# A change to a kernel

A Trainium2 kernel in raw Bass. Each change is traced through the code before it is run; then its result is given, and at the end why.

## The inputs

From the reference program:

~~~python
kernel_name = 'mk_flamingo_gated_d1_seqx_r4_1289a8'
~~~

The reference program's inputs, by name, type and shape:

~~~text
x: float32 [32, 128, 256]
ctx_1024: float32 [32, 128, 256]
g_xattn: float32 [1]
g_ffn: float32 [1]
L0_xattn_w: float32 [1, 1, 256]
L0_xattn_u: float32 [1, 1, 256]
L0_ffn_clip_x: float32 [1]
L0_ffn_clip_down: float32 [1]
L0_ffn_w_gate: float32 [704, 256]
L0_ffn_w_up: float32 [704, 256]
L0_ffn_w_down: float32 [256, 704]
~~~

## The kernel

This version passes the check below. Parts that the changes do not touch are left out, as marked.

~~~python
from contextlib import ExitStack
import concourse.bass as bass
from concourse import mybir
ALU = mybir.AluOpType
ACT = mybir.ActivationFunctionType
AX = mybir.AxisListType
F32 = mybir.dt.float32
BF16 = mybir.dt.bfloat16
I8 = mybir.dt.int8
P = 128
QMAX = 127.0
EPS = 1e-5
def wait(engine, semaphore, value):
    if isinstance(value, int) and value <= 0:
        return
    engine.wait_ge(semaphore, value)
def gated_rwkv_ffn(nc, x, ctx_kv, g_xattn, g_ffn, w, u, clip_x, clip_down, w_gate, w_up, w_down, out):
    SEQS, T, C = x.shape
    I = w_gate.shape[0]
    CH = C // P
    GS = 4
    GROUPS = SEQS // GS
    UNIT = GS * T
    GC = GS * C
    TOK = SEQS * T
    KI = I // P
    IR = I - KI * P
    KA = KI + 1
    BT = 1024
    BLOCKS = TOK // BT
    HB = KI * BT + BT // 2
    BS = BT // T
    SCW = UNIT + 2
    assert T == P and IR == P // 2 and UNIT == 512 and CH == 2 and GROUPS >= 5
    with ExitStack() as stack:
        def sb(name, shape, dt=F32):
            return stack.enter_context(nc.sbuf_tensor(name, shape, dt))
        def sem(name):
# ... lines 39 to 45 stand in the diff
        w_scale = sb("w_scale", [P, 2, KA])
        ident = sb("ident", [P, P])
        ident_b = sb("ident_b", [P, P], BF16)
        ones = sb("ones", [P, P])
        small = sb("small", [P, 64])
        peaks = sb("peaks", [P, GROUPS])
# ... lines 52 to 57 stand in the diff
            at[0] += cols
            assert at[0] <= BLOCKS * HB
            return hidden[:, at[0] - cols:at[0]]
        ctx_all = part(SEQS * C)
        ek = part(2 * UNIT).rearrange("p (s n) -> p s n", s=2)
        pk = part(2 * UNIT).rearrange("p (s n) -> p s n", s=2)
# ... lines 64 to 68 left out
        lnd = part(UNIT)
        rden = part(2 * UNIT).rearrange("p (s n) -> p s n", s=2)
        late = silu_out[:, :, :].rearrange("p s n -> p (s n)")
        mixed = late[:, 0:2 * UNIT].rearrange("p (s n) -> p s n", s=2)
        z = late[:, 2 * UNIT:2 * UNIT + GC]
        z_flat = z_t[:, :, :].rearrange("p h n -> p (h n)")
        W3 = 3 * KA * C
        w_nat = ctx_all[:, 0:W3].rearrange("p (m n) -> p m n", m=3)
        w_intb = ctx_all[:, W3:W3 + W3 // 2].bitcast(BF16).rearrange("p (m n) -> p m n", m=3)
# ... lines 78 to 88 stand in the diff
        wu_raw = small[:, 16:20]
        e_wu = small[:, 20:24]
        down_scale = small[:, 24:26]
        down_inv = small[:, 26:28]
        top_row = small[:, 28:29]
        w_inv = sb("w_inv", [P, 2, KA])
        down_diag = sb("down_diag", [P, CH, P])
        peak_diag = sb("peak_diag", [P, P])
        mix_scale = sb("mix_scale", [P, 2, KA])
        bn1 = sb("bn1", [P, GS, 6])
        mv1 = sb("mv1", [P, GS, 2])
        ve1 = sb("ve1", [P, GS])
        rs1 = sb("rs1", [P, GS])
        nr1 = sb("nr1", [P, GS])
        mr1 = sb("mr1", [P, GS])
        bn2 = sb("bn2", [P, GS, 6])
        mv2 = sb("mv2", [P, GS, 2])
        ve2 = sb("ve2", [P, GS])
        rs2 = sb("rs2", [P, GS])
        consts = sb("consts", [P, 3, GS])
        zero_tile = sb("zero_tile", [P, 2, GS + 1])
        zeros = zero_tile[:, :, :]
        s = {n: sem(n) for n in (
            "w_in", "small_in", "ctx_in", "x_in", "ones_set", "ident_set", "mask_set", "tanh_done", "ewu_done",
            "decay_set", "w_peak", "w_rec", "w_quant", "w_cast", "w_turned", "w_stored", "prep",
            "ek_done", "pk_done", "ekT", "pkT", "cur_e", "cur_p", "scan_e", "scan_p", "zero_e", "zero_p",
            "sum_e", "sum_p", "den_done", "ln_done", "rden_done", "mixed_done", "x1_done",
# ... lines 116 to 122 stand in the diff
        x_v = x.rearrange("b t c -> t b c")
        ctx_v = ctx_kv.rearrange("b t c -> t b c")
# ... lines 125 to 137 stand in the diff
        @block.sync
        def _(sp):
            for name, src in (("g_x", g_xattn), ("g_f", g_ffn), ("clx", clip_x), ("cld", clip_down)):
                sp.dma_start(S[name], src.rearrange("(a b) -> a b", a=1).broadcast_to([P, 1])).then_inc(s["small_in"], 16)
            with nc.allow_non_contiguous_dma("256 values, once"):
                sp.dma_start(wu_raw[:, 0:2], w.rearrange("a b (h c) -> c (a b h)", h=CH)).then_inc(s["small_in"], 16)
                sp.dma_start(wu_raw[:, 2:4], u.rearrange("a b (h c) -> c (a b h)", h=CH)).then_inc(s["small_in"], 16)
            def load(g):
                sp.dma_start(seqs(ctx_all, g * GS, GS), ctx_v[:, bass.ds(g * GS, GS), :]).then_inc(s["ctx_in"], 16)
                sp.dma_start(seqs(x_all, g * GS, GS), x_v[:, bass.ds(g * GS, GS), :]).then_inc(s["x_in"], 16)
            load(0)
            with sp.Fori(1, GROUPS) as g:
# ... lines 150 to 153 left out
            for m, src in ((0, w_gate), (1, w_up)):
                rows = w_nat[:, m, :].rearrange("p (k c) -> p k c", c=C)
                sp.dma_start(rows[:, 0:KI, :], src[0:KI * P, :].rearrange("(k p) c -> p k c", p=P)).then_inc(s["w_in"], 16)
                for half in range(2):
                    sp.dma_start(rows[half * IR:(half + 1) * IR, KI, :], src[KI * P:I, :]).then_inc(s["w_in"], 16)
            down = w_nat[:, 2, :].rearrange("p (h i) -> p h i", h=CH)
            sp.dma_start(down[:, :, 0:I], w_down.rearrange("(h p) i -> p h i", p=P)).then_inc(s["w_in"], 16)
            sp.dma_start(down[:, :, I:KA * P],
                         w_down.rearrange("(h p) i -> p h i", p=P)[:, :, KI * P:I]).then_inc(s["w_in"], 16)
            with sp.Fori(0, BLOCKS) as b:
                for half in range(4):
                    sp.wait_ge(s["sum_done"], 4 * b + half + 1)
                    sp.dma_start(out_v[:, bass.ds(b * BS + 2 * half, 2), :],
                                 seqs(x_all, b * BS + 2 * half, 2)).then_inc(s["out_done"], 16)
            sp.wait_ge(s["out_done"], 16 * 4 * BLOCKS)
        @block.gpsimd
        def _(pool):
            nc.gpsimd.memset(ones[:, :], 1.0).then_inc(s["ones_set"], 1)
# ... lines 172 to 175 left out
            nc.gpsimd.affine_select(out=ident[:, :], in_=ones[:, :], compare_op=ALU.is_equal, fill=0.0, base=0,
                                    pattern=[[-1, P]], channel_multiplier=1).then_inc(s["ident_set"], 1)
            pool.wait_ge(s["ident_set"], 1)
            nc.gpsimd.tensor_copy(ident_b[:, :], ident[:, :]).then_inc(s["ident_set"], 1)
# ... lines 180 to 183 left out
            def product(g, h):
                if not ok(g):
# ... lines 186 to 189 left out
                nc.gpsimd.tensor_tensor(pk[:, h, :].rearrange("p (b c) -> p b c", c=P),
                                        ek[:, h, :].rearrange("p (b c) -> p b c", c=P),
                                        seqs(ctx_all, g * GS, GS)[:, :, h * P:(h + 1) * P],
                                        ALU.mult).then_inc(s["pk_done"], 1)
            def zero(g, h, q, done, signal):
                if not ok(g):
# ... lines 196 to 198 left out
            def residual(g, h):
                if not ok(g):
# ... lines 201 to 207 left out
            def rstd1(g):
                if not ok(g):
                    return
                wait(pool, s["mv1_done"], g + 1)
                nc.gpsimd.tensor_scalar(ve1[:, :], mv1[:, :, 1], 1.0, EPS, ALU.mult, ALU.add).then_inc(s["ve1_done"], 1)
# ... lines 213 to 216 left out
                nc.gpsimd.tensor_tensor(nr1[:, :], rs1[:, :], consts[:, 2, :], ALU.mult)
                nc.gpsimd.tensor_tensor(mr1[:, :], rs1[:, :], mv1[:, :, 0], ALU.mult).then_inc(s["sc1_done"], 1)
            def rstd2(g):
                if not ok(g):
                    return
                wait(pool, s["mv2_done"], g + 1)
                nc.gpsimd.tensor_scalar(ve2[:, :], mv2[:, :, 1], 1.0, EPS, ALU.mult, ALU.add).then_inc(s["ve2_done"], 1)
# ... lines 224 to 230 left out
            def step(g):
                for h in range(2):
                    wait(pool, s["ctx_in"], 16 * g + 32) if ok(g + 1) and ok(g) else None
                    residual(g - 1, h)
                    zero(g, h, 0, s["scan_e"], s["zero_e"])
                    product(g + 1, h) if ok(g) else None
                    zero(g, h, 2, s["scan_p"], s["zero_p"])
# ... lines 238 to 243 stand in the diff
                    nc.gpsimd.tensor_tensor(xs, xs, ffn[:, i % 2, :], ALU.add).then_inc(s["sum_done"], 1)
        @block.scalar
        def _(act):
            act.wait_ge(s["small_in"], 96)
            nc.scalar.activation(S["tanh_x"], S["g_x"], ACT.Tanh).then_inc(s["tanh_done"], 1)
            nc.scalar.activation(S["tanh_f"], S["g_f"], ACT.Tanh).then_inc(s["tanh_done"], 1)
            nc.scalar.activation(S["sgx"], S["clx"], ACT.Exp, scale=-1.0).then_inc(s["tanh_done"], 1)
            nc.scalar.activation(S["sgd"], S["cld"], ACT.Exp, scale=-1.0).then_inc(s["tanh_done"], 1)
            nc.scalar.activation(e_wu, wu_raw, ACT.Exp).then_inc(s["ewu_done"], 1)
            def exp_k(g, h):
                if not ok(g):
# ... lines 255 to 262 left out
            def current(g, h):
                if not ok(g):
                    return
                n = 2 * g + h
                for q, ready, freed, signal in ((0, s["ekT"], s["sum_e"], s["cur_e"]),
# ... lines 268 to 270 left out
                    nc.scalar.activation(cur[:, h, q, :], ps[:, 2 * h + q, :], ACT.Copy,
                                         scale=e_wu[:, 2 + h:3 + h]).then_inc(signal, 1)
            def exp_z(g):
                if not ok(g):
# ... lines 275 to 278 left out
                for i in range(GS):
                    last = nc.scalar.activation(ez[:, i * C:(i + 1) * C], xs[:, i, :], ACT.Exp,
                                                scale=nr1[:, i:i + 1], bias=mr1[:, i:i + 1])
                last.then_inc(s["ez_done"], 1)
            def reciprocal(g, h):
                if not ok(g):
                    return
                n = 2 * g + h
                wait(act, s["den_done"], n + 1)
                wait(act, s["rden_done"], n)
                nc.scalar.activation(lnd, den[:, h, :], ACT.Ln).then_inc(s["ln_done"], 1)
                wait(act, s["ln_done"], n + 1)
                wait(act, s["mixed_done"], n - 1)
                nc.scalar.activation(rden[:, h, :], lnd, ACT.Exp, scale=-1.0).then_inc(s["rden_done"], 1)
            def keep_z(g):
                if not ok(g):
# ... lines 295 to 346 stand in the diff
            def link(ins):
                prep[0] += 1
                ins.then_inc(s["prep"], 1)
                dve.wait_ge(s["prep"], prep[0])
            dve.wait_ge(s["tanh_done"], 4)
            for n in ("sgx", "sgd"):
                link(nc.vector.tensor_scalar(S[n], S[n], 1.0, None, ALU.add))
                link(nc.vector.reciprocal(S[n], S[n]))
            dve.wait_ge(s["mask_set"], 3)
            dve.wait_ge(s["ident_set"], 2)
            dve.wait_ge(s["ewu_done"], 1)
            for h in range(CH):
                d = decay[:, h, :, :]
# ... lines 360 to 385 stand in the diff
                if not ok(g):
                    return
                wait(dve, s["x_in"], 16 * g + 16)
                wait(dve, s["mv1_done"], g)
                xs = seqs(x_all, g * GS, GS)
                for i in range(GS):
                    last = nc.vector.bn_stats(bn1[:, i, :], xs[:, i, :])
                last.then_inc(s["bn1_done"], 1)
                wait(dve, s["bn1_done"], g + 1)
                wait(dve, s["sc1_done"], g)
            def join1(g):
                if not ok(g):
                    return
                for i in range(GS):
                    last = nc.vector.bn_aggr(mv1[:, i, :], bn1[:, i, :])
                last.then_inc(s["mv1_done"], 1)
            def stats2(g):
                if not ok(g):
                    return
                wait(dve, s["x1_done"], 2 * g + 2)
                wait(dve, s["mv2_done"], g)
                xs = seqs(x_all, g * GS, GS)
                for i in range(GS):
                    last = nc.vector.bn_stats(bn2[:, i, :], xs[:, i, :])
                last.then_inc(s["bn2_done"], 1)
                wait(dve, s["bn2_done"], g + 1)
                wait(dve, s["z_done"], g)
                wait(dve, s["rs2_done"], g)
            def join2(g):
                if not ok(g):
                    return
                for i in range(GS):
                    last = nc.vector.bn_aggr(mv2[:, i, :], bn2[:, i, :])
                last.then_inc(s["mv2_done"], 1)
            def scan(g, h, q, ready, read, freed, signal):
                if not ok(g):
# ... lines 422 to 426 left out
                src = ps[:, 2 * h + q, :]
                nc.vector.tensor_tensor_scan(scans[:, h, 2 * q, 1:UNIT + 1], decay[:, h, 0, :], src, 0.0,
                                             ALU.mult, ALU.add)
                nc.vector.tensor_tensor_scan(scans[:, h, 2 * q + 1, 0:UNIT][:, ::-1], decay[:, h, 1, ::-1],
                                             src[:, ::-1], 0.0, ALU.mult, ALU.add).then_inc(signal, 1)
            def denominator(g, h):
                if not ok(g):
                    return
                n = 2 * g + h
                wait(dve, s["sum_e"], n + 1)
                wait(dve, s["ez_done"], g + 1)
                wait(dve, s["ln_done"], n - 1)
                nc.vector.scalar_tensor_tensor(den[:, h, :].rearrange("p (b c) -> p b c", c=P),
                                               ez.rearrange("p (b c) -> p b c", c=C)[:, :, h * P:(h + 1) * P], 1.0,
                                               ps[:, 4, :].rearrange("p (b c) -> p b c", c=P),
                                               ALU.add, ALU.mult).then_inc(s["den_done"], 1)
            def mix(g, h):
                if not ok(g):
                    return
                n = 2 * g + h
                wait(dve, s["sum_p"], n + 1)
                wait(dve, s["rden_done"], n + 1)
                wait(dve, s["x1_done"], n - 1)
                nc.vector.scalar_tensor_tensor(mixed[:, h, :], ps[:, 5, :], S["tanh_x"], rden[:, h, :],
                                               ALU.mult, ALU.mult).then_inc(s["mixed_done"], 1)
            def normalise(g):
                if not ok(g):
                    return
                wait(dve, s["rs2_done"], g + 1)
                wait(dve, s["zT"], g)
                wait(dve, s["peak_done"], g)
                xs = seqs(x_all, g * GS, GS)
                for i in range(GS):
                    last = nc.vector.tensor_scalar(z[:, i * C:(i + 1) * C], xs[:, i, :], mv2[:, i, 0:1],
                                                   rs2[:, i:i + 1], ALU.subtract, ALU.mult)
                last.then_inc(s["z_done"], 1)
                wait(dve, s["z_done"], g + 1)
                nc.vector.tensor_reduce(peaks[:, bass.ds(g, 1)], z, AX.X, ALU.max,
                                        apply_absolute_value=True).then_inc(s["peak_done"], 1)
# ... lines 466 to 554 stand in the diff
            def turn_in(g, h):
                if not ok(g):
                    return
                n = 2 * g + h
                for q, tile, ready, signal, cur_done, scanned in (
                        (0, ek, s["ek_done"], s["ekT"], s["cur_e"], s["scan_e"]),
# ... lines 561 to 564 left out
                    for i in range(GS):
                        last = nc.tensor.transpose(ps[:, 2 * h + q, i * T:(i + 1) * T],
                                                   tile[:, h, i * P:(i + 1) * P], ident[:, :])
                    last.then_inc(signal, 1)
            def turn_out(g, h, q, zeroed, cur_done, used, signal):
                if not ok(g):
# ... lines 571 to 575 left out
                for i in range(GS):
                    dst = ps[:, 4 + q, i * P:(i + 1) * P]
                    nc.tensor.matmul(dst, cur[:, h, q, i * T:(i + 1) * T], ident[:, :],
                                     start=True, stop=False, is_transpose=True)
                    nc.tensor.matmul(dst, scans[:, h, 2 * q, i * T:(i + 1) * T], ident[:, :],
                                     start=False, stop=False, is_transpose=True)
                    last = nc.tensor.matmul(dst, scans[:, h, 2 * q + 1, i * T + 1:(i + 1) * T + 1], ident[:, :],
                                            start=False, stop=True, is_transpose=True)
                last.then_inc(signal, 1)
# ... lines 585 to 588 left out
            def turn_z(g):
                if not ok(g):
                    return
                wait(pe, s["z_done"], g + 1)
                wait(pe, s["z_kept"], g)
                for h in range(CH):
                    for i in range(GS):
                        last = nc.tensor.transpose(ps[:, 6 + h, i * T:(i + 1) * T],
# ... lines 597 to 603 stand in the diff
                    sum_e(g, h)
# ... lines 605 to 680 stand in the diff
        'L0_ffn_w_gate', 'L0_ffn_w_up', 'L0_ffn_w_down']
def kernel(**inputs):
    import numpy as _np
    import concourse.bacc as _bacc
    from concourse import mybir as _mybir
    from concourse.bass_utils import run_bass_kernel_spmd as _run
# ... lines 687 to 696 left out
~~~

## The check

Each version is built for the chip and then run in the instruction-level simulator with its race detector on. The run must end, and the outputs must be finite and agree with the reference within bounds. A version can fail by a data race, a semaphore race, a deadlock, NaN or inf, wrong values, a read of memory that it has not written, or a refusal by the build. The simulator fills memory that was never written with NaN and refuses most reads of bytes that still belong to an earlier tile.

## Change 1, to the kernel above

~~~diff
--- before.py
+++ after.py
@@ -39,7 +39,7 @@
             return stack.enter_context(nc.semaphore(name))
         x_all = sb("x_all", [P, SEQS * C])
         z_t = sb("z_t", [P, CH, TOK])
-        xq = sb("xq", [P, 2, CH, BT], BF16)
+        xq = sb("xq", [P, 2, 2, CH, 512], BF16)
         wgT = sb("wgT", [P, CH, KA * P], BF16)
         wuT = sb("wuT", [P, CH, KA * P], BF16)
         wdT = sb("wdT", [P, KA, C], BF16)
@@ -52,6 +52,7 @@
         h_peaks = sb("h_peaks", [P, BLOCKS * KA])
         down_row = sb("down_row", [P, C])
         silu_out = sb("silu_out", [P, 2, BT])
+        up_out = sb("up_out", [P, BT])
         hidden = sb("hidden", [P, BLOCKS * HB])
         at = [0]
         def part(cols):
@@ -78,11 +79,13 @@
         w_int = ctx_all[:, W3 + W3 // 2:W3 + W3 // 2 + W3 // 4].bitcast(I8).rearrange("p (m n) -> p m n", m=3)
         W_GROUPS = -(-W3 // GC)
         assert W3 + W3 // 2 + W3 // 4 <= SEQS * C
-        x8 = sb("x8", [P, CH, BT], I8)
+        x8 = sb("x8", [P, 2, CH, 512], I8)
         hq = z_flat[:, 0:HB].bitcast(BF16).rearrange("p (s n) -> p s n", s=2)
         ffn = z_flat[:, HB:HB + 2 * 512].rearrange("p (s n) -> p s n", s=2)
         h8 = sb("h8", [P, 2, HB], I8)
         ps = stack.enter_context(nc.psum_tensor("ps", [P, 8, 512], F32))
+        EVEN = (KA + 1) // 2
+        ODD = KA // 2
         names = ["g_x", "g_f", "clx", "cld", "tanh_x", "tanh_f", "sgx", "sgd", "s_x", "inv_x", "s_h", "inv_h",
                  "top", "out_scale"]
         S = {n: small[:, i:i + 1] for i, n in enumerate(names)}
@@ -116,7 +119,7 @@
             "bn1_done", "mv1_done", "ve1_done", "rs1_done", "sc1_done", "ez_done",
             "bn2_done", "mv2_done", "ve2_done", "rs2_done", "z_done", "zT", "z_kept", "peak_done",
             "top_done", "topT", "top_row_done", "diag_done", "top_all", "scale_x", "x8_done", "xq_done", "gate_up",
-            "silu_done", "h_done", "hpeak_done",
+            "silu_done", "up_kept", "h_even", "h_odd", "hpeak_done",
             "h_top", "h_topT", "h_top_row", "h_diag", "h_top_all", "scale_h", "row_done", "row_ps",
             "h8_done", "hq_done", "down_done", "ffn_done", "sum_done", "out_done")}
         block = stack.enter_context(nc.Block())
@@ -125,13 +128,13 @@
         out_v = out.rearrange("b t c -> t b c")
         def ok(g):
             return not isinstance(g, int) or 0 <= g < GROUPS
-        def iterate(engine, step, last_skew, ahead):
+        def iterate(engine, step, last_skew, ahead, stop=None):
             first, end = last_skew, GROUPS - ahead
             for g in range(first):
                 step(g)
             with engine.Fori(first, end) as g:
                 step(g)
-            for g in range(end, GROUPS + last_skew):
+            for g in range(end, stop or GROUPS + last_skew):
                 step(g)
         def seqs(tile, first, n):
             return tile[:, bass.ds(first * C, n * C)].rearrange("p (b c) -> p b c", c=C)
@@ -238,6 +241,12 @@
                     rstd2(g - 2) if h == 0 else (rstd1(g + 1) if ok(g) else None)
             iterate(pool, step, 3, 1)
             with pool.Fori(0, BLOCKS) as b:
+                for k in range(0, KA, 2):
+                    pool.wait_ge(s["silu_done"], KA * b + k + 1)
+                    pool.wait_ge(s["up_kept"], EVEN * (b + 1) + k // 2 + 1)
+                    nc.gpsimd.tensor_tensor(hidden[:, bass.ds(b * HB + k * BT, BT)], silu_out[:, 0, :], up_out[:, :],
+                                            ALU.mult).then_inc(s["h_even"], 1)
+            with pool.Fori(0, BLOCKS) as b:
                 for i in range(4):
                     pool.wait_ge(s["ffn_done"], 4 * b + i + 1)
                     xs = x_all[:, bass.ds(b * BS * C + i * 2 * C, 2 * C)]
@@ -295,52 +304,77 @@
                     return
                 wait(act, s["zT"], g + 1)
                 nc.scalar.activation(z_t[:, :, bass.ds(g * UNIT, UNIT)], ps[:, 6:8, :], ACT.Copy).then_inc(s["z_kept"], 1)
+            def quantise_weights(m):
+                act.wait_ge(s["w_rec"], m + 1)
+                cols, parts = (C, KA) if m < 2 else (KA * P, CH)
+                inverse = w_inv[:, m, :] if m < 2 else down_inv
+                for i in range(parts):
+                    last = nc.scalar.activation(w_int[:, m, i * cols:(i + 1) * cols], w_nat[:, m, i * cols:(i + 1) * cols],
+                                                ACT.Copy, scale=inverse[:, i:i + 1])
+                last.then_inc(s["w_quant"], 1)
+                act.wait_ge(s["w_quant"], m + 1)
+                nc.scalar.activation(w_intb[:, m, :], w_int[:, m, :], ACT.Copy).then_inc(s["w_cast"], 1)
+            def keep_weights(m):
+                for h in range(CH):
+                    act.wait_ge(s["w_turned"], CH * m + h + 1)
+                    bank = ps[:, (2 * m + h) % 4, 0:KA * P // 2].bitcast(BF16)
+                    if m < 2:
+                        last = nc.scalar.activation((wgT, wuT)[m][:, h, :], bank, ACT.Copy)
+                    else:
+                        last = nc.scalar.activation(wdT[:, :, h * P:(h + 1) * P], bank.rearrange("p (k n) -> p k n", n=P),
+                                                    ACT.Copy)
+                    last.then_inc(s["w_stored"], 1)
             exp_k(0, 0)
             exp_k(0, 1)
             current(0, 0)
             def step(g):
+                if isinstance(g, int) and g == GROUPS + 1:
+                    nc.scalar.preload_act_table(ACT.Silu)
+                    for m in range(2):
+                        quantise_weights(m)
+                    for m in range(2):
+                        keep_weights(m)
+                if isinstance(g, int) and g == GROUPS + 2:
+                    quantise_weights(2)
                 for h in range(2):
                     exp_k(g + 1, h) if ok(g) else None
                     reciprocal(g - 1, 1) if h == 0 else reciprocal(g, 0)
                     current(g, 1) if h == 0 else (current(g + 1, 0) if ok(g) else None)
                     exp_z(g) if h == 0 else keep_z(g - 3)
             iterate(act, step, 3, 1)
-            for m in range(3):
-                act.wait_ge(s["w_quant"], m + 1)
-                nc.scalar.activation(w_intb[:, m, :], w_int[:, m, :], ACT.Copy).then_inc(s["w_cast"], 1)
-            for m, dst in ((0, wgT), (1, wuT)):
-                for h in range(CH):
-                    act.wait_ge(s["w_turned"], 2 * m + h + 1)
-                    nc.scalar.activation(dst[:, h, :], ps[:, 2 * m + h, 0:KA * P // 2].bitcast(BF16),
-                                         ACT.Copy).then_inc(s["w_stored"], 1)
-            for h in range(CH):
-                act.wait_ge(s["w_turned"], 5 + h)
-                nc.scalar.activation(wdT[:, :, h * P:(h + 1) * P],
-                                     ps[:, 4 + h, 0:KA * P // 2].bitcast(BF16).rearrange("p (k n) -> p k n", n=P),
-                                     ACT.Copy).then_inc(s["w_stored"], 1)
             def cast_x(b, sl):
-                act.wait_ge(s["x8_done"], b + 1)
-                wait(act, s["gate_up"], KA * (b - 1))
-                nc.scalar.activation(xq[:, sl, :, :], x8[:, :, :], ACT.Copy).then_inc(s["xq_done"], 1)
+                for j in range(2):
+                    act.wait_ge(s["x8_done"], 2 * b + j + 1)
+                    wait(act, s["gate_up"], KA * (b - 1))
+                    nc.scalar.activation(xq[:, sl, j, :, :], x8[:, j, :, :], ACT.Copy).then_inc(s["xq_done"], 1)
             cast_x(0, 0)
             for b in range(BLOCKS):
                 for k in range(KA):
                     if k == 2 and b + 1 < BLOCKS:
                         cast_x(b + 1, (b + 1) % 2)
                     cols = BT if k < KI else BT // 2
-                    n = KA * b + k
-                    act.wait_ge(s["gate_up"], n + 1)
+                    banks = [ps[:, 4 * (k % 2) + 2 * m:4 * (k % 2) + 2 * m + 2, :].rearrange("p a n -> p (a n)")[:, 0:cols]
+                             for m in range(2)]
+                    act.wait_ge(s["gate_up"], KA * b + k + 1)
+                    if b == 0 and k == 0:
+                        act.wait_ge(s["scale_x"], 1)
+                    if k % 2 == 0:
+                        wait(act, s["h_even"], EVEN * b + k // 2)
+                    else:
+                        wait(act, s["h_odd"], ODD * (b + 1) + k // 2)
+                    nc.scalar.activation(silu_out[:, k % 2, 0:cols], banks[0],
+                                         ACT.Silu, scale=mix_scale[:, 0, k:k + 1]).then_inc(s["silu_done"], 1)
+                    if k % 2 == 0:
+                        nc.scalar.activation(up_out[:, :], banks[1], ACT.Copy,
+                                             scale=mix_scale[:, 1, k:k + 1]).then_inc(s["up_kept"], 1)
+            keep_weights(2)
+            for b in range(BLOCKS):
+                for k in range(KA):
+                    act.wait_ge(s["h8_done"], KA * b + k + 1)
                     if k == 0:
-                        act.wait_ge(s["scale_x"], 1)
-                    act.wait_ge(s["h_done"], n + 1)
-                    nc.scalar.activation(silu_out[:, k % 2, 0:cols],
-                                         ps[:, 4 * (k % 2):4 * (k % 2) + 2, :].rearrange("p a n -> p (a n)")[:, 0:cols],
-                                         ACT.Silu, scale=mix_scale[:, 0, k:k + 1]).then_inc(s["silu_done"], 1)
-            with act.Fori(0, BLOCKS // 2) as bb:
-                for sl in range(2):
-                    act.wait_ge(s["h8_done"], 2 * bb + sl + 1)
-                    act.wait_ge(s["down_done"], 8 * bb + 4 * sl + 1)
-                    nc.scalar.activation(hq[:, sl, :], h8[:, sl, :], ACT.Copy).then_inc(s["hq_done"], 1)
+                        wait(act, s["down_done"], 4 * (b - 1))
+                    cols = slice(k * BT, min((k + 1) * BT, HB))
+                    nc.scalar.activation(hq[:, b % 2, cols], h8[:, b % 2, cols], ACT.Copy).then_inc(s["hq_done"], 1)
         @block.vector
         def _(dve):
             prep = [0]
@@ -360,26 +394,15 @@
                 link(nc.vector.tensor_scalar(d, d, e_wu[:, h:h + 1], None, ALU.mult))
             rows = [w_nat[:, m, :].rearrange("p (k c) -> p k c", c=C) for m in range(2)]
             down = w_nat[:, 2, :].rearrange("p (h i) -> p h i", h=CH)
-            def weight_scales():
+            def weight_scales(m):
                 dve.wait_ge(s["w_in"], 128)
-                for m in range(2):
-                    link(nc.vector.tensor_reduce(w_scale[:, m, :], rows[m], AX.X, ALU.max, apply_absolute_value=True))
-                link(nc.vector.tensor_scalar(w_scale[:, :, :], w_scale[:, :, :], 1.0 / QMAX, None, ALU.mult))
-                link(nc.vector.reciprocal(w_inv[:, :, :], w_scale[:, :, :]))
-            def quantise_gate_up():
-                for m in range(2):
-                    for k in range(KA):
-                        last = nc.vector.tensor_scalar(w_int[:, m, k * C:(k + 1) * C], rows[m][:, k, :],
-                                                       w_inv[:, m, k:k + 1], None, ALU.mult)
-                    last.then_inc(s["w_quant"], 1)
-            def quantise_down():
+                link(nc.vector.tensor_reduce(w_scale[:, m, :], rows[m], AX.X, ALU.max, apply_absolute_value=True))
+                link(nc.vector.tensor_scalar(w_scale[:, m, :], w_scale[:, m, :], 1.0 / QMAX, None, ALU.mult))
+                nc.vector.reciprocal(w_inv[:, m, :], w_scale[:, m, :]).then_inc(s["w_rec"], 1)
+            def down_scales():
                 link(nc.vector.tensor_reduce(down_scale, down, AX.X, ALU.max, apply_absolute_value=True))
                 link(nc.vector.tensor_scalar(down_scale, down_scale, 1.0 / QMAX, None, ALU.mult))
-                link(nc.vector.reciprocal(down_inv, down_scale))
-                for h in range(CH):
-                    last = nc.vector.tensor_scalar(w_int[:, 2, h * KA * P:(h + 1) * KA * P], down[:, h, :],
-                                                   down_inv[:, h:h + 1], None, ALU.mult)
-                last.then_inc(s["w_quant"], 1)
+                nc.vector.reciprocal(down_inv, down_scale).then_inc(s["w_rec"], 1)
                 for h in range(CH):
                     link(nc.vector.tensor_scalar(down_diag[:, h, :], ident[:, :], down_scale[:, h:h + 1], None, ALU.mult))
             def stats1(g):
@@ -466,89 +489,107 @@
             stats1(0)
             join1(0)
             def step(g):
-                last_steps = isinstance(g, int) and g >= GROUPS
                 for h in range(2):
                     scan(g, h, 0, s["ekT"], s["cur_e"], s["sum_e"], s["scan_e"])
                     denominator(g - 1, 1) if h == 0 else denominator(g, 0)
-                    if h == 0:
-                        stats2(g - 2)
-                    else:
-                        stats1(g + 1) if ok(g) else None
+                    stats2(g - 2) if h == 0 else (stats1(g + 1) if ok(g) else None)
                     scan(g, h, 1, s["pkT"], s["cur_p"], s["sum_p"], s["scan_p"])
-                    if last_steps and (g, h) == (GROUPS, 0):
-                        weight_scales()
-                    if last_steps and (g, h) == (GROUPS, 1):
-                        quantise_gate_up()
-                    if last_steps and (g, h) == (GROUPS + 1, 0):
-                        quantise_down()
-                    if h == 0:
-                        join2(g - 2)
-                    else:
-                        join1(g + 1) if ok(g) else None
+                    join2(g - 2) if h == 0 else (join1(g + 1) if ok(g) else None)
                     mix(g - 1, 1) if h == 0 else mix(g, 0)
                 normalise(g - 2)
-            iterate(dve, step, 3, 1)
+            iterate(dve, step, 3, 1, GROUPS)
+            last_g = GROUPS - 1
+            denominator(last_g, 1)
+            stats2(last_g - 1)
+            weight_scales(0)
+            join2(last_g - 1)
+            mix(last_g, 1)
+            weight_scales(1)
+            stats2(last_g)
+            normalise(last_g - 1)
+            join2(last_g)
+            down_scales()
+            normalise(last_g)
             def global_peak(tile, count, names_, quotient, scale, inverse):
                 done, turned, row, diag, every, ready = names_
                 nc.vector.tensor_reduce(S["top"], tile, AX.X, ALU.max, apply_absolute_value=True).then_inc(s[done], 1)
                 dve.wait_ge(s[turned], 1)
-                nc.vector.tensor_reduce(top_row[0:1, :], ps[0:1, 6, 0:P], AX.X, ALU.max).then_inc(s[row], 1)
+                nc.vector.tensor_reduce(top_row[0:1, :], ps[0:1, 4, 0:P], AX.X, ALU.max).then_inc(s[row], 1)
                 dve.wait_ge(s[every], 1)
-                link(nc.vector.tensor_scalar(scale, ps[:, 7, 0:1], quotient, 1.0 / QMAX, ALU.mult, ALU.mult))
+                link(nc.vector.tensor_scalar(scale, ps[:, 5, 0:1], quotient, 1.0 / QMAX, ALU.mult, ALU.mult))
                 link(nc.vector.reciprocal(inverse, scale))
             dve.wait_ge(s["peak_done"], GROUPS)
             global_peak(peaks[:, :], GROUPS, ("top_done", "topT", "top_row_done", None, "top_all", None),
                         S["sgx"], S["s_x"], S["inv_x"])
             nc.vector.tensor_scalar(mix_scale[:, :, :], w_scale[:, :, :], S["s_x"], None, ALU.mult).then_inc(s["scale_x"], 1)
             dve.wait_ge(s["scale_x"], 1)
-            nc.vector.sem_inc(s["h_done"], 2)
+            nc.vector.sem_inc(s["h_odd"], ODD)
             def quantise_x(b):
                 dve.wait_ge(s["z_kept"], GROUPS)
-                nc.vector.tensor_scalar(x8[:, :, :], z_t[:, :, bass.ds(b * BT, BT)], S["inv_x"], None,
-                                        ALU.mult).then_inc(s["x8_done"], 1)
+                for j in range(2):
+                    nc.vector.tensor_scalar(x8[:, j, :, :], z_t[:, :, bass.ds(b * BT + j * 512, 512)], S["inv_x"], None,
+                                            ALU.mult).then_inc(s["x8_done"], 1)
             quantise_x(0)
-            def hidden_block(b, more):
-                for k in range(KA):
-                    cols = BT if k < KI else BT // 2
-                    n = KA * b + k
-                    tile = hidden[:, bass.ds(b * HB + k * BT, cols)]
-                    dve.wait_ge(s["silu_done"], n + 1)
-                    nc.vector.scalar_tensor_tensor(
-                        tile, ps[:, 4 * (k % 2) + 2:4 * (k % 2) + 4, :].rearrange("p a n -> p (a n)")[:, 0:cols],
-                        mix_scale[:, 1, k:k + 1], silu_out[:, k % 2, 0:cols], ALU.mult, ALU.mult).then_inc(s["h_done"], 1)
-                    if k == 1 and more:
-                        dve.wait_ge(s["xq_done"], b + 1)
-                        quantise_x(b + 1)
-                    dve.wait_ge(s["h_done"], n + 3)
-                    nc.vector.tensor_reduce(h_peaks[:, bass.ds(n, 1)], tile, AX.X, ALU.max,
-                                            apply_absolute_value=True).then_inc(s["hpeak_done"], 1)
-            with dve.Fori(0, BLOCKS - 1) as b:
-                hidden_block(b, True)
-            hidden_block(BLOCKS - 1, False)
+            def multiply(b, k):
+                cols = BT if k < KI else BT // 2
+                dve.wait_ge(s["silu_done"], KA * b + k + 1)
+                nc.vector.scalar_tensor_tensor(
+                    hidden[:, bass.ds(b * HB + k * BT, cols)],
+                    ps[:, 6:8, :].rearrange("p a n -> p (a n)")[:, 0:cols],
+                    mix_scale[:, 1, k:k + 1], silu_out[:, 1, 0:cols], ALU.mult, ALU.mult).then_inc(s["h_odd"], 1)
+            def peak(b, k):
+                cols = BT if k < KI else BT // 2
+                if k % 2:
+                    dve.wait_ge(s["h_odd"], ODD * (b + 1) + k // 2 + 1)
+                else:
+                    dve.wait_ge(s["h_even"], EVEN * b + k // 2 + 1)
+                nc.vector.tensor_reduce(h_peaks[:, bass.ds(KA * b + k, 1)], hidden[:, bass.ds(b * HB + k * BT, cols)],
+                                        AX.X, ALU.max, apply_absolute_value=True).then_inc(s["hpeak_done"], 1)
+            def hidden_block(b, first, last):
+                if not last:
+                    dve.wait_ge(s["xq_done"], 2 * b + 2)
+                    quantise_x(b + 1)
+                multiply(b, 1)
+                if not first:
+                    peak(b - 1, 4)
+                peak(b, 1)
+                peak(b, 0)
+                multiply(b, 3)
+                peak(b, 3)
+                multiply(b, 5)
+                peak(b, 2)
+                peak(b, 5)
+            hidden_block(0, True, False)
+            with dve.Fori(1, BLOCKS - 1) as b:
+                hidden_block(b, False, False)
+            hidden_block(BLOCKS - 1, False, True)
+            peak(BLOCKS - 1, 4)
             dve.wait_ge(s["hpeak_done"], BLOCKS * KA)
             global_peak(h_peaks[:, :], KA, ("h_top", "h_topT", "h_top_row", None, "h_top_all", None),
                         S["sgd"], S["s_h"], S["inv_h"])
             link(nc.vector.tensor_tensor(S["out_scale"], S["s_h"], S["tanh_f"], ALU.mult))
             dve.wait_ge(s["row_ps"], 1)
             link(nc.vector.tensor_scalar(down_row[:, :], ps[:, 2, 0:C], S["out_scale"], None, ALU.mult))
-            def quantise_h(b, sl):
-                nc.vector.tensor_scalar(h8[:, sl, :], hidden[:, bass.ds(b * HB, HB)], S["inv_h"], None,
-                                        ALU.mult).then_inc(s["h8_done"], 1)
-            quantise_h(0, 0)
-            def scale_out(b, sl, more):
+            def quantise_h(b, k):
+                cols = BT if k < KI else BT // 2
+                if k == 0:
+                    wait(dve, s["hq_done"], KA * (b - 1))
+                nc.vector.tensor_scalar(h8[:, b % 2, k * BT:k * BT + cols], hidden[:, b * HB + k * BT:b * HB + k * BT + cols],
+                                        S["inv_h"], None, ALU.mult).then_inc(s["h8_done"], 1)
+            for k in range(KA):
+                quantise_h(0, k)
+            for b in range(BLOCKS):
+                if b + 1 < BLOCKS:
+                    for k in range(KA):
+                        quantise_h(b + 1, k)
                 for i in range(4):
                     n = 4 * b + i
-                    if i == 1 and more:
-                        quantise_h(b + 1, 1 - sl)
-                    dve.wait_ge(s["down_done"], 4 * b + i + 6)
+                    dve.wait_ge(s["down_done"], n + 1)
                     wait(dve, s["sum_done"], n - 1)
-                    bank = ps[:, 4 + i % 4, :]
                     for j in range(2):
-                        last = nc.vector.tensor_tensor(ffn[:, i % 2, j * C:(j + 1) * C], bank[:, j * C:(j + 1) * C],
+                        last = nc.vector.tensor_tensor(ffn[:, i % 2, j * C:(j + 1) * C], ps[:, 4 + i, j * C:(j + 1) * C],
                                                        down_row[:, :], ALU.mult)
                     last.then_inc(s["ffn_done"], 1)
-            for b in range(BLOCKS):
-                scale_out(b, b % 2, b < BLOCKS - 1)
         @block.tensor
         def _(pe):
             pe.wait_ge(s["ident_set"], 2)
@@ -597,7 +638,18 @@
                                                    z[:, i * C + h * P:i * C + (h + 1) * P], ident[:, :])
                 last.then_inc(s["zT"], 1)
             turn_in(0, 0)
+            def turn_weights(m):
+                pe.wait_ge(s["w_cast"], m + 1)
+                for h in range(CH):
+                    bank = ps[:, (2 * m + h) % 4, 0:KA * P // 2].bitcast(BF16)
+                    for k in range(KA):
+                        at_ = k * C + h * P if m < 2 else (h * KA + k) * P
+                        last = nc.tensor.transpose(bank[:, k * P:(k + 1) * P], w_intb[:, m, at_:at_ + P], ident_b[:, :])
+                    last.then_inc(s["w_turned"], 1)
             def step(g):
+                if isinstance(g, int) and g == GROUPS + 2:
+                    for m in range(2):
+                        turn_weights(m)
                 for h in range(2):
                     sum_p(g - 1, 1) if h == 0 else sum_p(g, 0)
                     turn_in(g, 1) if h == 0 else (turn_in(g + 1, 0) if ok(g) else None)
@@ -605,76 +657,63 @@
                     if h == 0:
                         turn_z(g - 3)
             iterate(pe, step, 3, 1)
-            for m in range(2):
-                pe.wait_ge(s["w_cast"], m + 1)
-                for h in range(CH):
-                    bank = ps[:, 2 * m + h, 0:KA * P // 2].bitcast(BF16)
-                    for k in range(KA):
-                        last = nc.tensor.transpose(bank[:, k * P:(k + 1) * P],
-                                                   w_intb[:, m, k * C + h * P:k * C + (h + 1) * P], ident_b[:, :])
-                    last.then_inc(s["w_turned"], 1)
-            pe.wait_ge(s["w_cast"], 3)
-            for h in range(CH):
-                bank = ps[:, 4 + h, 0:KA * P // 2].bitcast(BF16)
-                for k in range(KA):
-                    last = nc.tensor.transpose(bank[:, k * P:(k + 1) * P],
-                                               w_intb[:, 2, (h * KA + k) * P:(h * KA + k + 1) * P], ident_b[:, :])
-                last.then_inc(s["w_turned"], 1)
             def every_partition(done, turned, row, every):
                 pe.wait_ge(s[done], 1)
-                nc.tensor.transpose(ps[0:1, 6, 0:P], S["top"], ident[:, :]).then_inc(s[turned], 1)
+                nc.tensor.transpose(ps[0:1, 4, 0:P], S["top"], ident[:, :]).then_inc(s[turned], 1)
                 pe.wait_ge(s[row], 1)
-                nc.tensor.matmul(ps[:, 7, 0:1], ones[0:1, :], top_row[0:1, :], start=True, stop=True).then_inc(s[every], 1)
-            pe.wait_ge(s["z_kept"], GROUPS)
+                nc.tensor.matmul(ps[:, 5, 0:1], ones[0:1, :], top_row[0:1, :], start=True, stop=True).then_inc(s[every], 1)
             every_partition("top_done", "topT", "top_row_done", "top_all")
             pe.wait_ge(s["scale_x"], 1)
-            pe.wait_ge(s["w_stored"], 6)
+            pe.wait_ge(s["w_stored"], 4)
+            pe.wait_ge(s["z_kept"], GROUPS)
+            pe.sem_inc(s["up_kept"], EVEN)
             def gate_up(b, sl):
-                pe.wait_ge(s["xq_done"], b + 1)
                 for k in range(KA):
-                    n = KA * b + k
-                    pe.wait_ge(s["h_done"], n + 1)
+                    if k % 2 == 0:
+                        pe.wait_ge(s["up_kept"], EVEN * (b + 1) + k // 2)
+                    else:
+                        pe.wait_ge(s["h_odd"], ODD * (b + 1) + k // 2)
                     for m, wT in ((0, wgT), (1, wuT)):
-                        if k < KI:
+                        for j in range(2):
+                            if k == 0 and m == 0:
+                                pe.wait_ge(s["xq_done"], 2 * b + j + 1)
                             for h in range(CH):
-                                for j in range(2):
-                                    last = nc.tensor.matmul(ps[:, 4 * (k % 2) + 2 * m + j, :],
-                                                            wT[:, h, k * P:(k + 1) * P],
-                                                            xq[:, sl, h, j * 512:(j + 1) * 512],
-                                                            start=(h == 0), stop=(h == CH - 1))
-                        else:
-                            for j in range(2):
-                                for h in range(CH):
-                                    last = nc.tensor.matmul(ps[j * IR:(j + 1) * IR, 4 * (k % 2) + 2 * m, :],
-                                                            wT[:, h, k * P:k * P + IR],
-                                                            xq[:, sl, h, j * 512:(j + 1) * 512],
-                                                            start=(h == 0), stop=(h == CH - 1))
+                                dst = ps[:, 4 * (k % 2) + 2 * m + j, :] if k < KI else \
+                                    ps[j * IR:(j + 1) * IR, 4 * (k % 2) + 2 * m, :]
+                                rows_ = P if k < KI else IR
+                                last = nc.tensor.matmul(dst, wT[:, h, k * P:k * P + rows_], xq[:, sl, j, h, :],
+                                                        start=(h == 0), stop=(h == CH - 1))
                     last.then_inc(s["gate_up"], 1)
             with pe.Fori(0, BLOCKS, 2) as b:
                 for sl in range(2):
                     gate_up(b + sl, sl)
-            pe.wait_ge(s["h_done"], KA * BLOCKS + 2)
+            pe.wait_ge(s["up_kept"], EVEN * (BLOCKS + 1))
+            turn_weights(2)
+            pe.wait_ge(s["h_odd"], ODD * (BLOCKS + 1))
             every_partition("h_top", "h_topT", "h_top_row", "h_top_all")
             for h in range(CH):
                 last = nc.tensor.matmul(ps[:, 2, h * P:(h + 1) * P], ones[:, :], down_diag[:, h, :], start=True, stop=True)
             last.then_inc(s["row_ps"], 1)
-            pe.sem_inc(s["down_done"], 5)
             def down(b, sl):
-                pe.wait_ge(s["hq_done"], b + 1)
-                for i in range(4):
-                    wait(pe, s["ffn_done"], 4 * b + i - 3)
-                    for j in range(2):
-                        t = 2 * i + j
-                        for k in range(KI):
-                            nc.tensor.matmul(ps[:, 4 + i, j * C:(j + 1) * C],
-                                             hq[:, sl, k * BT + t * P:k * BT + (t + 1) * P], wdT[:, k, :],
-                                             start=(k == 0), stop=False)
-                        lo = t * P >= BT // 2
-                        col = KI * BT + t * P - (BT // 2 if lo else 0)
-                        rows_ = slice(IR, P) if lo else slice(0, IR)
-                        last = nc.tensor.matmul(ps[:, 4 + i, j * C:(j + 1) * C], hq[rows_, sl, col:col + P],
-                                                wdT[rows_, KI, :], start=False, stop=True)
-                    last.then_inc(s["down_done"], 1)
+                for k in range(KA):
+                    pe.wait_ge(s["hq_done"], KA * b + k + 1)
+                    for i in range(4):
+                        if k == 0:
+                            wait(pe, s["ffn_done"], 4 * b + i - 3)
+                        for j in range(2):
+                            t = 2 * i + j
+                            if k < KI:
+                                lhs, rhs = hq[:, sl, k * BT + t * P:k * BT + (t + 1) * P], wdT[:, k, :]
+                            else:
+                                rows_ = slice(IR, P) if t * P >= BT // 2 else slice(0, IR)
+                                col = KI * BT + t * P % (BT // 2)
+                                lhs, rhs = hq[rows_, sl, col:col + P], wdT[rows_, KI, :]
+                            last = nc.tensor.matmul(ps[:, 4 + i, j * C:(j + 1) * C], lhs, rhs,
+                                                    start=(k == 0 and j == 0), stop=(k == KA - 1),
+                                                    skip_group_check=True)
+                        if k == KA - 1:
+                            last.then_inc(s["down_done"], 1)
+            pe.wait_ge(s["w_stored"], 6)
             for b in range(BLOCKS):
                 down(b, b % 2)
 _INS = ['x', 'ctx_1024', 'g_xattn', 'g_ffn', 'L0_xattn_w', 'L0_xattn_u', 'L0_ffn_clip_x', 'L0_ffn_clip_down',
~~~

### Trace

1. Hunks in order.
 - `xq` becomes [P,2,2,CH,512]; `x8` becomes [P,2,CH,512].
 - `up_out` [P,BT] is new; `EVEN`, `ODD` are new.
 - Semaphore `h_done` is replaced by `up_kept`, `h_even`, `h_odd`.
 - `iterate` gains `stop`.
 - Pool multiplies even k into `hidden`.
 - ACT takes the weight quantising, the PSUM copies of weights (banks 0-3), `up_out`, and `hq` per k.
 - DVE: `weight_scales(m)` and `down_scales` signal `w_rec`; the skewed tail is written by hand; the peak uses banks 4 and 5; x, hidden and h8 work is split.
 - PE: `turn_weights` in banks 0-3, new `gate_up` waits, `turn_weights(2)` moved after all `gate_up`, `down` reordered with k outermost.

2. Sizes. The peaks run over k = 0..5 and `hpeak_done` is awaited at BLOCKS * KA, so KA = 6, KI = 5, EVEN = ODD = 3, HB = 5*1024+512 = 5632, W3 = 3*6*256 = 4608. The weights need 4608+2304+1152 = 8064 columns, so SEQS*C is at least 8064; SEQS = 32 fits, giving GROUPS = 8 and BLOCKS = 4. `up_out` adds 4 KiB. The growth is small.

3. Main gate/up loop semaphores. PE raises `up_kept` by 3, then waits 3 at b=0,k=0; 4 at k=2; 5 at k=4; 6 at b=1,k=0. ACT increments after reading banks 0-3, so each wait is met by the read that frees them. Odd k: DVE presets `h_odd` to 3; PE waits 3, 4, 5 for k=1, 3, 5, and `multiply` has read banks 6,7 behind `silu_done`. ACT rewrites `up_out` only after `h_even` reaches 3b+k/2. Could PE's increment meet a wait meant for ACT's? ACT's first increment lies behind `gate_up` >= 1, which follows PE's `sem_inc`, so the order is fixed. The Pool operands `silu_out`, `up_out` and `hidden` are all SBUF, as the Trainium skill's PSUM page demands of GpSimd.

4. xq slots. `cast_x(2)` waits `gate_up` >= 6, the end of block 0, before reusing slot 0. DVE waits `xq_done` >= 2b+2 before `quantise_x(b+1)` overwrites x8. For b=0 that is 2, produced by `cast_x(0, 0)`. These agree.

5. The DVE tail. The call changed to `iterate(dve, step, 3, 1, GROUPS)`, so with GROUPS = 8 the steps end at g = 7, whose last act is `normalise(5)`. Completed `normalise` calls are 0..5, so `z_done` ends at 6; only `last.then_inc(s["z_done"], 1)` in `normalise` raises it in the printed code.
 - `denominator(7,1)`: needs `sum_e`, `ez_done`, `ln_done` from PE and ACT; their steps still run.
 - `stats2(6)`: waits `x1_done` >= 14, `mv2_done` >= 6, then `wait(dve, s["z_done"], g)` = 6. Met.
 - `weight_scales(0)`: `w_in` 128 is eight DMAs of 16. Then `join2(6)` makes `mv2_done` 7, and `mix(7,1)` follows, then `weight_scales(1)`.
 - `stats2(7)`: waits `x1_done` >= 16, `mv2_done` >= 7 (met), and after the bn_stats, `wait(dve, s["z_done"], g)` with g = 7.

6. Who brings `z_done` to 7? The seventh increment is in `normalise(6)`. The new order is `stats2(last_g)`, then `normalise(last_g - 1)`, then `join2(last_g)`. So `normalise(6)` stands behind `stats2(7)` on the same DVE stream, and that stream is in order. Is the wait possibly inside `join2` instead? The printed `stats2` ends with `wait(dve, s["bn2_done"], g + 1)`, `wait(dve, s["z_done"], g)`, `wait(dve, s["rs2_done"], g)`, all before `def join2`. The helper `wait` skips only for values <= 0; 7 is issued.

7. Comparison with the former order: step 8 ran `stats2(6)`, `join2(6)`, `normalise(6)`; step 9 ran `stats2(7)` with `z_done` at 7. The split tail moved the wait ahead of its own producer. The argument holds for any GROUPS: `stats2(GROUPS-1)` wants GROUPS-1 increments and only GROUPS-2 have been issued. DVE halts there, PE's `turn_z(6)` waits `z_done` >= 7, and `peak_done` never reaches GROUPS. This is certain on every schedule.

8. Another place: the late `turn_weights(2)`. It reads `w_intb[:, 2, :]`, which is `hidden` columns 6144 to 6912, since `ctx_all` is the first part of `hidden`. Block 1 writes `hidden` 5632..6656 (Pool, k=0) and 6656..7680 (DVE, k=1) before `up_kept` reaches 15. The down weights would be replaced by fp32 products read as bf16, ordered by semaphores and so no race. The low halves would include exponent 255 patterns, giving NaN or inf in `wdT`. That lies after the halt of step 7 and is never reached.

9. Later code, briefly. `down` starts each bank only at `k == 0 and j == 0`; by the skill's PSUM page the j=1 half finds its bits clear and overwrites, which is right. `quantise_h(2, 0)` waits `hq_done` 6, the end of the cast of block 0. ACT's `hq` reuse waits `down_done` 4(b-1). No fault here.

10. Early weight turning in banks 0-3: PE reaches it at g = 10, behind `w_cast`, itself behind `w_rec`, which DVE signals after its last scans. `w_rec` 1 and 2 are issued before the stuck wait, so ACT goes on that far; `quantise_weights(2)` needs `w_rec` 3 from `down_scales`, behind the stuck wait as well.

11. Weighing: two faults. The clobbered down weights would give NaN or inf, but the self-blocked DVE wait on `z_done` comes first and is unconditional. The forecast is a deadlock at `stats2(last_g)`.

Verdict before the run: it deadlocks (chance of passing: 2 in 100).

### Result

The version deadlocked.

~~~text
DeadlockException: Deadlock detected!
simulate(): machine quiescent with 17 timeline(s) still parked — deadlock:
  core 0 I-1424: parked on SemWait { wait: SyncWait { sync_type: semaphore, id: 144, ant_name: Some("z_done"), wait_mode: sem_ge_imm, wait_value: Some(7), wait_reg: None }, receive_overhead_ns: 11 }
  core 0 I-2255: parked on SemWait { wait: SyncWait { sync_type: semaphore, id: 144, ant_name: Some("z_done"), wait_mode: sem_ge_imm, wait_value: Some(7), wait_reg: None }, receive_overhead_ns: 12 }
  core 0 I-2724: parked on SemWait { wait: SyncWait { sync_type: semaphore, id: 174, ant_name: Some("sum_done"), wait_mode: sem_ge_reg, wait_value: None, wait_reg: Some("SP_tmp_103") }, receive_overhead_ns: 0 }
  core 0 I-413: parked on SemWait { wait: SyncWait { sync_type: semaphore, id: 141, ant_name: Some("mv2_done"), wait_mode: sem_ge_imm, wait_value: Some(8), wait_reg: None }, receive_overhead_ns: 35 }
  core 0 I-817: parked on SemWait { wait: SyncWait { sync_type: semaphore, id: 114, ant_name: Some("w_turned"), wait_mode: sem_ge_imm, wait_value: Some(1), wait_reg: None }, receive_overhead_ns: 8 }
[cut]
~~~

## Trying a fix

Steps 5 to 7 found the stop: I-1424 or I-2255, parked on `z_done` >= 7, is `stats2(last_g)` ahead of `normalise(last_g - 1)`, which therefore has to move first. Step 8's overwrite of the down weights is mended too, by turning them before `gate_up` fills `hidden`.

~~~diff
--- before.py
+++ after.py
@@ -348,4 +348,5 @@
                     wait(act, s["gate_up"], KA * (b - 1))
                     nc.scalar.activation(xq[:, sl, j, :, :], x8[:, j, :, :], ACT.Copy).then_inc(s["xq_done"], 1)
+            keep_weights(2)
             cast_x(0, 0)
             for b in range(BLOCKS):
@@ -368,5 +369,4 @@
                         nc.scalar.activation(up_out[:, :], banks[1], ACT.Copy,
                                              scale=mix_scale[:, 1, k:k + 1]).then_inc(s["up_kept"], 1)
-            keep_weights(2)
             for b in range(BLOCKS):
                 for k in range(KA):
@@ -506,6 +506,6 @@
             mix(last_g, 1)
             weight_scales(1)
+            normalise(last_g - 1)
             stats2(last_g)
-            normalise(last_g - 1)
             join2(last_g)
             down_scales()
@@ -663,7 +663,9 @@
                 pe.wait_ge(s[row], 1)
                 nc.tensor.matmul(ps[:, 5, 0:1], ones[0:1, :], top_row[0:1, :], start=True, stop=True).then_inc(s[every], 1)
+            pe.wait_ge(s["w_stored"], 4)
+            turn_weights(2)
             every_partition("top_done", "topT", "top_row_done", "top_all")
             pe.wait_ge(s["scale_x"], 1)
-            pe.wait_ge(s["w_stored"], 4)
+            pe.wait_ge(s["w_stored"], 6)
             pe.wait_ge(s["z_kept"], GROUPS)
             pe.sem_inc(s["up_kept"], EVEN)
@@ -689,5 +691,4 @@
                     gate_up(b + sl, sl)
             pe.wait_ge(s["up_kept"], EVEN * (BLOCKS + 1))
-            turn_weights(2)
             pe.wait_ge(s["h_odd"], ODD * (BLOCKS + 1))
             every_partition("h_top", "h_topT", "h_top_row", "h_top_all")
~~~

`normalise(6)` now supplies the seventh `z_done` before `stats2(7)` waits for it. The down weights leave `w_intb` before any product enters `hidden`; `w_stored` 4 frees banks 0 and 1, and 6 guards their reuse. ACT reaches `keep_weights(2)` after its last `keep_z`, so no cycle of waits is seen. The remaining risk is a race or refusal in the rewritten later phases, which the stop hid; left-out lines add some doubt. Chance of passing: 77 in 100.

The patched version passed the check.

The run confirms the reordered tail and the earlier down-weight turn together; neither of the two mends was tested alone, and the patched version was not run on a chip. The patch cures the fault, and gives up the turn after all `gate_up` work: ACT now runs `keep_weights(2)` before `cast_x(0, 0)`, and PE waits for `w_stored` 6 before `gate_up`. The later wait for 6 is redundant.

## Why change 1 failed

An in-order stream cannot pass a wait whose missing increment it issues itself further on. No printed line but the one in `normalise` raises `z_done`. Before the change every `stats2(g)` ran one step after `normalise(g - 1)`. A chip would hang too; the Trainium skill's page on debugging hangs lists an unsatisfiable semaphore wait as a cause.

The trace in hindsight. The forecast was right, with the true cause. Steps 5 and 6 decided it. The result settles the group count assumed in step 2.

Step 10 is false where it says "PE reaches it at g = 10": in the version of change 1 PE parks in its `step(9)` at `turn_z(6)`, on the wait that step 7 of the trace names, so `w_turned` stays below 1.

Step 8's second fault holds by arithmetic. The NaN or inf that step 8 predicted was not run.

To carry over. When a skewed loop's tail is written out by hand, replay each helper's waits in the new order and check that each awaited increment that the same stream supplies is issued earlier in it. When a read is moved later, check which writes now come before it into the aliased columns.
